# A change to a kernel

A Trainium2 kernel in Tile for eight cores. Each change is traced through the code before it is run; then its result is given, and at the end why.

## The inputs

From the reference program:

~~~python
kernel_name = 'mk_xattn_ffn_d1_seqx_r2_a79cbe'
~~~

The reference program's inputs, by name, type and shape, before any split over the cores:

~~~text
x: bfloat16 [16, 224, 512]
ctx_768: bfloat16 [16, 750, 384]
L0_xattn_Wq: bfloat16 [512, 512]
L0_xattn_bq: bfloat16 [512]
L0_xattn_Wk: bfloat16 [512, 384]
L0_xattn_bk: bfloat16 [512]
L0_xattn_Wv: bfloat16 [512, 384]
L0_xattn_bv: bfloat16 [512]
L0_xattn_Wo: bfloat16 [512, 512]
L0_xattn_bo: bfloat16 [512]
L0_ffn_w1: bfloat16 [8, 512, 256]
L0_ffn_b1: bfloat16 [8, 256]
L0_ffn_w2: bfloat16 [8, 256, 512]
L0_ffn_b2: bfloat16 [8, 512]
L0_ffn_centroids: bfloat16 [8, 512]
L0_ffn_w_route: bfloat16 [8, 512]
~~~

## The kernel

This version passes the check below.

~~~python
import math
from concourse import mybir
from concourse.libnrt import PhysicalAddress, get_dma_mask_from_physical, logical_to_physical_core_id
from concourse.masks import make_identity
F32 = mybir.dt.float32
BF = mybir.dt.bfloat16
AF = mybir.ActivationFunctionType
ALU = mybir.AluOpType
CORES = 8
NB = 2
T = 224
TP = 112
D = 512
C = 384
KV = 750
JT = 125
NJ = 6
H = 16
E = 8
SCALE = 1.0 / (32.0 ** 0.5)
EPS = 1e-5
def input_shard_spec():
    s = ("core_a", "core_b", "hbm")
    return {"x": (s, None, None), "ctx_768": (s, None, None)}
def kernel(tc, ins, outs):
    nc = tc.nc
    ins = {k: v[tuple(slice(None) for _ in v.shape)] for k, v in ins.items()}
    out = outs[0][:, :, :]
    x, ctx = ins["x"], ins["ctx_768"]
    Wq, Wk, Wv, Wo = (ins["L0_xattn_W" + c] for c in "qkvo")
    bq, bk, bv, bo = (ins["L0_xattn_b" + c] for c in "qkvo")
    w1, b1, w2, b2 = (ins["L0_ffn_" + c] for c in ("w1", "b1", "w2", "b2"))
    cent, wroute = ins["L0_ffn_centroids"], ins["L0_ffn_w_route"]
    from contextlib import ExitStack
    with ExitStack() as es:
        cp = es.enter_context(tc.sbuf_pool(name="const", bufs=1))
        wk2 = es.enter_context(tc.sbuf_pool(name="work", bufs=2))
        pp = es.enter_context(tc.sbuf_pool(name="probs", bufs=4))
        ps_s = es.enter_context(tc.psum_pool(name="ps_s", bufs=2))
        ps_o = es.enter_context(tc.psum_pool(name="ps_o", bufs=1))
        ps_g = es.enter_context(tc.psum_pool(name="ps_g", bufs=3))
        def gen(shape, dt=F32):
            return ps_g.tile(shape, dt, name="gen", tag="gen")
        xt = [cp.tile([TP, 2, D], BF, name=f"x{b}") for b in range(NB)]
        small = cp.tile([28, 128], BF, name="small")
        rt = cp.tile([2 * E, D], BF, name="rt")
        bo_b = cp.tile([TP, D], BF, name="bo_b")
        b2p = cp.tile([128, D], BF, name="b2p")
        w1s = cp.tile([128, 4, E, 256], BF, name="w1s")
        w2s = cp.tile([128, 16, D], BF, name="w2s")
        WqT = cp.tile([128, 4, D], BF, name="WqT")
        WkT = cp.tile([128, 3, D], BF, name="WkT")
        WvT = cp.tile([128, 3, D], BF, name="WvT")
        WoT = cp.tile([128, 4, D], BF, name="WoT")
        ctxT = [cp.tile([128, 3, 752], BF, name=f"ctxT{b}") for b in range(NB)]
        ctx_f = ctx.rearrange("b s c -> (b s) c")
        off = [0, 2]
        nc.scalar.dma_start(out=xt[0][:], in_=x[0].rearrange("(t p) d -> p t d", p=TP))
        nc.sync.dma_start_transpose(out=WkT[:], in_=Wk)
        nc.sync.dma_start_transpose(out=ctxT[0][:], in_=ctx_f[0:752, :])
        nc.sync.dma_start_transpose(out=WqT[:], in_=Wq)
        nc.sync.dma_start_transpose(out=WvT[:], in_=Wv)
        nc.scalar.dma_start(out=small[0:4, :], in_=bq.rearrange("(m p) -> m p", p=128))
        nc.scalar.dma_start(out=small[4:8, :], in_=bk.rearrange("(m p) -> m p", p=128))
        nc.scalar.dma_start(out=small[8:12, :], in_=bv.rearrange("(m p) -> m p", p=128))
        nc.scalar.dma_start(out=small[12:28, :], in_=b1.rearrange("e (h p) -> (e h) p", p=128))
        nc.sync.dma_start_transpose(out=ctxT[1][:], in_=ctx_f[748:1500, :])
        nc.sync.dma_start_transpose(out=WoT[:], in_=Wo)
        ident = cp.tile([128, 128], BF, name="ident")
        make_identity(nc, ident[:])
        mhalf = cp.tile([128, 1], F32, name="mhalf")
        nc.gpsimd.memset(mhalf[:], -0.5)
        econst = cp.tile([128, E], F32, name="econst")
        nc.gpsimd.memset(econst[:], math.e)
        Vaug = [cp.tile([JT, NJ, H, 33], BF, name=f"V{b}") for b in range(NB)]
        for b in range(NB):
            nc.gpsimd.memset(Vaug[b][:, :, :, 32:33], 1.0)
        attnT = [cp.tile([128, 4, T], BF, name=f"attnT{b}") for b in range(NB)]
        x1 = [cp.tile([TP, 2, D], F32, name=f"x1{b}") for b in range(NB)]
        x1nT = [cp.tile([128, 4, T], BF, name=f"x1nT{b}") for b in range(NB)]
        gp = [cp.tile([TP, 2, 128], BF, name=f"gp{b}") for b in range(NB)]
        gB = [cp.tile([128, E, T], BF, name=f"gB{b}") for b in range(NB)]
        gT = [cp.tile([128, T], BF, name=f"gT{b}") for b in range(NB)]
        pre = [cp.tile([128, 16, T], BF, name=f"pre{b}") for b in range(NB)]
        for b in range(NB):
            nc.gpsimd.memset(gp[b][:], 0.0)
        nc.gpsimd.memset(b2p[:], 0.0)
        def late_loads():
            nc.sync.dma_start(out=xt[1][:], in_=x[1].rearrange("(t p) d -> p t d", p=TP))
            nc.sync.dma_start(out=bo_b[:], in_=bo.rearrange("(o d) -> o d", o=1).to_broadcast([TP, D]))
            nc.sync.dma_start(out=rt[0:E, :], in_=cent)
            nc.sync.dma_start(out=rt[E:2 * E, :], in_=wroute)
            nc.sync.dma_start(out=b2p[0:E, :], in_=b2)
            for e in range(E):
                nc.sync.dma_start(out=w1s[:, :, e, :], in_=w1[e].rearrange("(k p) h -> p k h", p=128))
            for i in range(4):
                nc.sync.dma_start(out=w2s[:, 4 * i:4 * i + 4, :],
                                  in_=w2[2 * i:2 * i + 2].rearrange("e (h p) d -> p (e h) d", p=128))
        cols = cp.tile([128, 28], F32, name="cols")
        wr = cp.tile([128, 4, 16], BF, name="wr")
        def rsqrt(ap, n):
            nc.gpsimd.tensor_tensor(ap, ap, mhalf[:n, :], ALU.pow)
        def bias_cols():
            pt = gen([128, 28], BF)
            nc.tensor.transpose(pt[:], small[:], ident[:28, :28])
            nc.vector.tensor_copy(cols[:], pt[:])
        def route_weights():
            csq = cp.tile([E, D], F32, name="csq")
            cn = cp.tile([E, 1], F32, name="cn")
            nc.gpsimd.tensor_tensor(csq[:], rt[0:E, :], rt[0:E, :], ALU.mult)
            nc.vector.reduce_sum(cn[:], csq[:], axis=mybir.AxisListType.X)
            nc.vector.tensor_scalar(cn[:], cn[:], 1e-24, None, ALU.max)
            rsqrt(cn[:], E)
            nc.vector.tensor_scalar(rt[0:E, :], rt[0:E, :], cn[:], None, ALU.mult)
        def route_weights_T():
            pr = gen([128, 4, 16], BF)
            for k in range(4):
                nc.tensor.transpose(pr[:, k, :], rt[:, k * 128:(k + 1) * 128], ident[:16, :16])
            nc.vector.tensor_copy(wr[:], pr[:])
        def layernorm(src, dst, tag):
            st = wk2.tile([TP, 6], F32, name="st", tag="st" + tag)
            mv = wk2.tile([TP, 2], F32, name="mv", tag="mv" + tag)
            rs = wk2.tile([TP, 1], F32, name="rs", tag="rs" + tag)
            nc.vector.bn_stats(st[:], src)
            nc.vector.bn_aggr(mv[:], st[:])
            nc.vector.tensor_scalar(rs[:], mv[:, 1:2], EPS, None, ALU.add)
            rsqrt(rs[:], TP)
            nc.vector.tensor_scalar(dst, src, mv[:, 0:1], rs[:], ALU.subtract, ALU.mult)
            return mv, rs
        xb = [cp.tile([TP, 2, D], F32, name=f"xb{b}") for b in range(NB)]
        xnT = [cp.tile([128, 4, T], BF, name=f"xnT{b}") for b in range(NB)]
        QT = [cp.tile([128, 4, T], BF, name=f"QT{b}") for b in range(NB)]
        KT = [cp.tile([128, 4, KV], BF, name=f"KT{b}") for b in range(NB)]
        def transposes(src, n=4):
            p = gen([128, n, TP], BF)
            for k in range(n):
                nc.tensor.transpose(p[:, k, :], src[:, k * 128:(k + 1) * 128], ident[:TP, :TP])
            return p
        xn1 = [cp.tile([TP, 2, D], BF, name=f"xn1{b}") for b in range(NB)]
        def ln1_stats(b):
            for t in range(2):
                layernorm(xt[b][:, t, :], xn1[b][:, t, :], "1")
                nc.gpsimd.tensor_tensor(xb[b][:, t, :], xt[b][:, t, :], bo_b[:], ALU.add)
        def ln1_T(b, t):
            p = transposes(xn1[b][:, t, :])
            nc.vector.tensor_copy(xnT[b][:, :, t * TP:(t + 1) * TP], p[:])
        def qproj(b, m2):
            p = gen([128, 2, T])
            for i in range(2):
                m = m2 * 2 + i
                for k in range(4):
                    nc.tensor.matmul(p[:, i, :], lhsT=WqT[:, k, m * 128:(m + 1) * 128],
                                     rhs=xnT[b][:, k, :], start=(k == 0), stop=(k == 3))
            nc.vector.tensor_tensor(
                QT[b][:, m2 * 2:m2 * 2 + 2, :], p[:],
                cols[:, m2 * 2:m2 * 2 + 2].unsqueeze(2).to_broadcast([128, 2, T]), ALU.add)
        def kproj(b, g, h):
            p = gen([128, 375])
            for k in range(3):
                nc.tensor.matmul(p[:], lhsT=WkT[:, k, g * 128:(g + 1) * 128],
                                 rhs=ctxT[b][:, k, off[b] + h * 375:off[b] + (h + 1) * 375],
                                 start=(k == 0), stop=(k == 2))
            nc.vector.tensor_scalar(KT[b][:, g, h * 375:(h + 1) * 375], p[:],
                                    cols[:, 4 + g:5 + g], None, ALU.add)
        def vproj(b, j):
            p = gen([JT, D])
            for k in range(3):
                nc.tensor.matmul(p[:], lhsT=ctxT[b][:, k, off[b] + j * JT:off[b] + (j + 1) * JT],
                                 rhs=WvT[:, k, :], start=(k == 0), stop=(k == 2))
            nc.vector.tensor_copy(Vaug[b][:, j, :, 0:32], p[:].rearrange("p (h d) -> p h d", d=32))
        attn = [cp.tile([128, 2, D], BF, name=f"attn{b}") for b in range(NB)]
        def scores(b, g, r):
            pts = [ps_s.tile([JT, 2, 512], F32, name="s", tag="s") for _ in range(2)]
            for jj in range(2):
                j = r * 2 + jj
                for hh in range(4):
                    nc.tensor.matmul(pts[hh // 2][:, hh % 2, jj * T:(jj + 1) * T],
                                     lhsT=KT[b][32 * hh:32 * hh + 32, g, j * JT:(j + 1) * JT],
                                     rhs=QT[b][32 * hh:32 * hh + 32, g, :],
                                     start=True, stop=True)
            pbs = []
            for half in range(2):
                pb = pp.tile([JT, 2, 2, T], BF, name="pb", tag="pb")
                nc.scalar.activation(
                    pb[:], pts[half][:, :, 0:2 * T].rearrange("p h (j t) -> p h j t", t=T),
                    AF.Exp, scale=SCALE)
                pbs.append(pb)
            return pbs
        opool = {}
        def av(b, g, r, pbs):
            if r == 0:
                opool["o"] = ps_o.tile([128, 2, 4, 33], F32, name="o", tag="o")
            o = opool["o"]
            first = r == 0
            for half in range(2):
                for h2 in range(2):
                    hh = half * 2 + h2
                    for jj in range(2):
                        j = r * 2 + jj
                        for qt in range(2):
                            nc.tensor.matmul(o[:, qt, hh, :],
                                             lhsT=pbs[half][:, h2, jj, qt * 96:qt * 96 + 128],
                                             rhs=Vaug[b][:, j, g * 4 + hh, :],
                                             start=first, stop=(j == NJ - 1), skip_group_check=True)
                            first = False
            if r == 2:
                rc = wk2.tile([128, 2, 4], F32, name="rc", tag="rc")
                nc.vector.reciprocal(rc[:], o[:, :, :, 32])
                nc.vector.tensor_tensor(
                    attn[b][:, :, g * 128:(g + 1) * 128].rearrange("p q (h d) -> p q h d", d=32),
                    o[:, :, :, 0:32], rc[:].unsqueeze(3).to_broadcast([128, 2, 4, 32]), ALU.mult)
        def attn_T(b, g):
            p = gen([128, 2, 128], BF)
            for qt in range(2):
                nc.tensor.transpose(p[:, qt, :], attn[b][:, qt, g * 128:(g + 1) * 128], ident[:])
            nc.vector.tensor_scalar(attnT[b][:, g, 0:128], p[:, 0, :], cols[:, 8 + g:9 + g], None, ALU.add)
            nc.vector.tensor_scalar(attnT[b][:, g, 128:T], p[:, 1, 32:128], cols[:, 8 + g:9 + g], None, ALU.add)
        ln2 = {}
        def wo(b, t):
            p = gen([TP, D])
            for g in range(4):
                nc.tensor.matmul(p[:], lhsT=attnT[b][:, g, t * TP:(t + 1) * TP], rhs=WoT[:, g, :],
                                 start=(g == 0), stop=(g == 3))
            nc.vector.tensor_tensor(x1[b][:, t, :], p[:], xb[b][:, t, :], ALU.add)
            xn = wk2.tile([TP, D], BF, name="x1n", tag="x1n")
            ln2[b, t] = (xn, *layernorm(x1[b][:, t, :], xn[:], "2"))
        def x1n_T(b, t):
            p = transposes(ln2[b, t][0])
            nc.vector.tensor_copy(x1nT[b][:, :, t * TP:(t + 1) * TP], p[:])
        def logits(b, t):
            _, mv, rs = ln2[b, t]
            pl = gen([TP, 16])
            for k in range(4):
                nc.tensor.matmul(pl[:], lhsT=x1nT[b][:, k, t * TP:(t + 1) * TP], rhs=wr[:, k, :],
                                 start=(k == 0), stop=(k == 3))
            lg = wk2.tile([TP, 16], F32, name="lg", tag="lg")
            nc.vector.tensor_copy(lg[:], pl[:])
            inv = wk2.tile([TP, 1], F32, name="inv", tag="inv")
            nc.vector.tensor_tensor(inv[:], rs[:], rs[:], ALU.mult)
            nc.vector.tensor_scalar(inv[:], inv[:], mv[:, 1:2], float(D), ALU.mult, ALU.mult)
            nc.vector.tensor_scalar(inv[:], inv[:], 1e-24, None, ALU.max)
            rsqrt(inv[:], TP)
            l8 = wk2.tile([TP, E], F32, name="l8", tag="l8")
            nc.vector.scalar_tensor_tensor(l8[:], lg[:, 0:E], inv[:], lg[:, E:16], ALU.mult, ALU.add)
            m8 = wk2.tile([TP, E], F32, name="m8", tag="m8")
            nc.vector.max(m8[:], l8[:])
            lm = wk2.tile([TP, E], F32, name="lm", tag="lm")
            nc.vector.tensor_scalar(lm[:], l8[:], m8[:, 0:1], None, ALU.subtract)
            ex = wk2.tile([TP, E], F32, name="ex", tag="ex")
            nc.gpsimd.tensor_tensor(ex[:], econst[:TP, :], lm[:], ALU.pow)
            gm = wk2.tile([TP, E], F32, name="gm", tag="gm")
            sm = wk2.tile([TP, 1], F32, name="sm", tag="sm")
            nc.vector.scalar_tensor_tensor(gm[:], l8[:], m8[:, 1:2], ex[:], ALU.is_ge, ALU.mult, accum_out=sm[:])
            nc.vector.reciprocal(sm[:], sm[:])
            nc.vector.tensor_scalar(gp[b][:, t, 0:E], gm[:], sm[:], None, ALU.mult)
        def gates_T(b, t):
            p = gen([128, TP], BF)
            nc.tensor.transpose(p[:], gp[b][:, t, :], ident[:TP, :TP])
            nc.vector.tensor_copy(gT[b][:, t * TP:(t + 1) * TP], p[:])
        def gates_B(b, t):
            for e4 in range(2):
                p = gen([128, 4, TP])
                for e in range(4):
                    c = e4 * 4 + e
                    nc.tensor.matmul(p[:, e, :], lhsT=gp[b][:, t, c:c + 1].to_broadcast([TP, 128]),
                                     rhs=ident[:TP, :TP], start=True, stop=True)
                nc.vector.tensor_copy(gB[b][:, e4 * 4:e4 * 4 + 4, t * TP:(t + 1) * TP], p[:])
        def w1mm(b, e):
            p = gen([128, 2, T])
            for h in range(2):
                for k in range(4):
                    nc.tensor.matmul(p[:, h, :], lhsT=w1s[:, k, e, h * 128:(h + 1) * 128], rhs=x1nT[b][:, k, :],
                                     start=(k == 0), stop=(k == 3))
            return p
        def gate_mul(b, e):
            nc.vector.tensor_tensor(pre[b][:, 2 * e:2 * e + 2, :], pre[b][:, 2 * e:2 * e + 2, :],
                                    gB[b][:, e:e + 1, :].to_broadcast([128, 2, T]), ALU.mult)
        def ffn1_early(b, e):
            p = w1mm(b, e)
            nc.vector.tensor_tensor(
                pre[b][:, 2 * e:2 * e + 2, :], p[:],
                cols[:, 12 + 2 * e:14 + 2 * e].unsqueeze(2).to_broadcast([128, 2, T]), ALU.add)
        def gelu_early(b, n):
            for q in range(16 // n):
                sl = slice(q * n, (q + 1) * n)
                nc.scalar.activation(pre[b][:, sl, :], pre[b][:, sl, :], AF.Gelu)
                for e in range(q * n // 2, (q + 1) * n // 2):
                    gate_mul(b, e)
        def ffn1(b, e):
            p = w1mm(b, e)
            for h in range(2):
                kt = 2 * e + h
                nc.scalar.activation(pre[b][:, kt, :], p[:, h, :], AF.Gelu, bias=cols[:, 12 + kt:13 + kt])
        def ffn2(b, t, dst, c0=0, c1=D):
            p = gen([TP, c1 - c0])
            for k in range(16):
                nc.tensor.matmul(p[:], lhsT=pre[b][:, k, t * TP:(t + 1) * TP], rhs=w2s[:, k, c0:c1],
                                 start=(k == 0), stop=False)
            nc.tensor.matmul(p[:], lhsT=gT[b][:, t * TP:(t + 1) * TP], rhs=b2p[:, c0:c1], start=False, stop=True)
            nc.vector.tensor_tensor(dst, p[:], x1[b][:, t, c0:c1], ALU.add)
        HC = D // 2
        y = [cp.tile([TP, 2, D], BF, name="y0"), cp.tile([TP, D], BF, name="y1"),
             cp.tile([TP, HC], BF, name="y2"), cp.tile([TP, HC], BF, name="y3")]
        rv = [cp.tile([TP, CORES, 2, D], BF, name="rv0"), cp.tile([TP, CORES, D], BF, name="rv1"),
              cp.tile([TP, CORES, HC], BF, name="rv2"), cp.tile([TP, CORES, HC], BF, name="rv3")]
        ET = mybir.EngineType
        with tc.manual_schedule(engines={ET.PE, ET.Activation, ET.SP}):
            late_loads()
            bias_cols()
            ln1_stats(0)
            kproj(0, 0, 0)
            kproj(0, 0, 1)
            kproj(0, 1, 0)
            ln1_T(0, 0)
            ln1_T(0, 1)
            kproj(0, 1, 1)
            qproj(0, 0)
            pend = scores(0, 0, 0)
            route_weights()
            ln1_stats(1)
            fill = []
            fill.append([lambda: vproj(0, 0), lambda: vproj(0, 1)])
            fill.append([lambda: vproj(0, 2), lambda: vproj(0, 3)])
            fill.append([lambda: vproj(0, 4), lambda: vproj(0, 5)])
            fill.append([lambda: qproj(0, 1), lambda: kproj(0, 2, 0)])
            fill.append([lambda: kproj(0, 2, 1), lambda: ln1_T(1, 0)])
            fill.append([lambda: kproj(0, 3, 0), lambda: kproj(0, 3, 1)])
            fill.append([lambda: ln1_T(1, 1), lambda: qproj(1, 0)])
            fill.append([lambda: qproj(1, 1), lambda: kproj(1, 0, 0)])
            fill.append([lambda: kproj(1, 0, 1), lambda: vproj(1, 0)])
            fill.append([lambda: vproj(1, 1), lambda: vproj(1, 2)])
            fill.append([lambda: route_weights_T(), lambda: vproj(1, 3), lambda: attn_T(0, 0)])
            fill.append([lambda: vproj(1, 4), lambda: vproj(1, 5), lambda: attn_T(0, 1)])
            fill.append([lambda: kproj(1, 1, 0), lambda: kproj(1, 1, 1), lambda: attn_T(0, 2)])
            fill.append([lambda: attn_T(0, 3), lambda: wo(0, 0), lambda: wo(0, 1)])
            fill.append([lambda: kproj(1, 2, 0), lambda: kproj(1, 2, 1)])
            fill.append([lambda: x1n_T(0, 0), lambda: x1n_T(0, 1), lambda: kproj(1, 3, 0)])
            fill.append([lambda: logits(0, 0), lambda: logits(0, 1), lambda: ffn1_early(0, 0)])
            fill.append([lambda: kproj(1, 3, 1), lambda: ffn1_early(0, 1)])
            fill.append([lambda: gates_B(0, 0), lambda: gates_T(0, 0), lambda: ffn1_early(0, 2)])
            fill.append([lambda: gates_B(0, 1), lambda: gates_T(0, 1), lambda: ffn1_early(0, 3)])
            fill.append([lambda: ffn1_early(0, 4)])
            fill.append([lambda: ffn1_early(0, 5)])
            fill.append([lambda: ffn1_early(0, 6)])
            fill.append([lambda: ffn1_early(0, 7)])
            rounds = [(b, g, r) for b in range(NB) for g in range(4) for r in range(3)]
            for i, rd in enumerate(rounds):
                for f in fill[i]:
                    f()
                nxt = scores(*rounds[i + 1]) if i + 1 < len(rounds) else None
                av(*rd, pend)
                pend = nxt
                if i == 20:
                    attn_T(1, 0)
                    attn_T(1, 1)
            gelu_early(0, 4)
            attn_T(1, 2)
            attn_T(1, 3)
            wo(1, 0)
            wo(1, 1)
            ffn2(0, 0, y[0][:, 0, :])
            x1n_T(1, 0)
            x1n_T(1, 1)
            ffn2(0, 1, y[0][:, 1, :])
            logits(1, 0)
            logits(1, 1)
            ffn1(1, 0)
            ffn1(1, 1)
            gates_B(1, 0)
            gates_B(1, 1)
            gates_T(1, 0)
            gates_T(1, 1)
            gate_mul(1, 0)
            gate_mul(1, 1)
            for e in range(2, E):
                ffn1(1, e)
                gate_mul(1, e)
            ffn2(1, 0, y[1][:])
            ffn2(1, 1, y[2][:], 0, HC)
            ffn2(1, 1, y[3][:], HC, D)
        ov = out.rearrange("(r b) (t p) d -> b t p r d", b=2, p=TP)
        with tc.collective(replica_groups=[list(range(8))], shared_outs=[t[:] for t in rv], sems=4) as cc:
            for arm in tc.SwitchCoreId([ET.Pool, ET.SP], n=128):
                me = arm.logical
                rank = me % CORES
                base = me - rank
                def phys(r):
                    return logical_to_physical_core_id(base + r, arm.node_id_4)
                dst = PhysicalAddress.from_phys(phys(0), node_id=arm.node_id_4)
                mask = get_dma_mask_from_physical(phys(rank), phys(0))
                for i in range(4):
                    cc.remote_dma(rv[i][:, rank], y[i][:], remote_sem=cc.sems[i],
                                  pid=dst.pnc, routing_id=dst.rid, dma_engine_mask=mask)
                if rank == 0:
                    n = sum(bin(get_dma_mask_from_physical(phys(r), phys(0))).count("1") for r in range(CORES))
                    for i in range(4):
                        cc.wait_inc(cc.sems[i], n, acquire=[rv[i][:]])
                    for t in range(2):
                        nc.sync.dma_start(out=ov[0, t], in_=rv[0][:, :, t, :])
                    nc.sync.dma_start(out=ov[1, 0], in_=rv[1][:])
                    nc.sync.dma_start(out=ov[1, 1][:, :, 0:HC], in_=rv[2][:])
                    nc.sync.dma_start(out=ov[1, 1][:, :, HC:D], in_=rv[3][:])
~~~

## The check

Each version is built for the chip and then run in the instruction-level simulator with its race detector on. The run must end, and the outputs must be finite and agree with the reference within bounds. A version can fail by a data race, a semaphore race, a deadlock, NaN or inf, wrong values, a read of memory that it has not written, or a refusal by the build. The simulator fills memory that was never written with NaN and refuses most reads of bytes that still belong to an earlier tile. Tile gives a tile its slot at its first write; tiles of one tag take their slots in the order in which the code first writes them, while other ready work may be reordered; a deadlock over slots is found when the kernel is built.

## Change 1, to the kernel above

~~~diff
--- before.py
+++ after.py
@@ -1,5 +1,5 @@
 import math
-from concourse import mybir
+from concourse import bass, mybir
 from concourse.libnrt import PhysicalAddress, get_dma_mask_from_physical, logical_to_physical_core_id
 from concourse.masks import make_identity
 F32 = mybir.dt.float32
@@ -19,11 +19,13 @@
 E = 8
 SCALE = 1.0 / (32.0 ** 0.5)
 EPS = 1e-5
+RMIN, RMAX = 1e-25, 1e25
 def input_shard_spec():
     s = ("core_a", "core_b", "hbm")
     return {"x": (s, None, None), "ctx_768": (s, None, None)}
 def kernel(tc, ins, outs):
     nc = tc.nc
+    ET = mybir.EngineType
     ins = {k: v[tuple(slice(None) for _ in v.shape)] for k, v in ins.items()}
     out = outs[0][:, :, :]
     x, ctx = ins["x"], ins["ctx_768"]
@@ -35,6 +37,7 @@
     with ExitStack() as es:
         cp = es.enter_context(tc.sbuf_pool(name="const", bufs=1))
         wk2 = es.enter_context(tc.sbuf_pool(name="work", bufs=2))
+        fb = es.enter_context(tc.sbuf_pool(name="fb", bufs=1))
         pp = es.enter_context(tc.sbuf_pool(name="probs", bufs=4))
         ps_s = es.enter_context(tc.psum_pool(name="ps_s", bufs=2))
         ps_o = es.enter_context(tc.psum_pool(name="ps_o", bufs=1))
@@ -68,9 +71,9 @@
         nc.sync.dma_start_transpose(out=WoT[:], in_=Wo)
         ident = cp.tile([128, 128], BF, name="ident")
         make_identity(nc, ident[:])
-        mhalf = cp.tile([128, 1], F32, name="mhalf")
+        mhalf = cp.tile([128, 2], F32, name="mhalf")
         nc.gpsimd.memset(mhalf[:], -0.5)
-        econst = cp.tile([128, E], F32, name="econst")
+        econst = cp.tile([128, 2, E], F32, name="econst")
         nc.gpsimd.memset(econst[:], math.e)
         Vaug = [cp.tile([JT, NJ, H, 33], BF, name=f"V{b}") for b in range(NB)]
         for b in range(NB):
@@ -99,47 +102,61 @@
         cols = cp.tile([128, 28], F32, name="cols")
         wr = cp.tile([128, 4, 16], BF, name="wr")
         def rsqrt(ap, n):
-            nc.gpsimd.tensor_tensor(ap, ap, mhalf[:n, :], ALU.pow)
+            nc.gpsimd.tensor_tensor(ap, ap, mhalf[:n, 0:1], ALU.pow)
         def bias_cols():
             pt = gen([128, 28], BF)
             nc.tensor.transpose(pt[:], small[:], ident[:28, :28])
             nc.vector.tensor_copy(cols[:], pt[:])
-        def route_weights():
-            csq = cp.tile([E, D], F32, name="csq")
-            cn = cp.tile([E, 1], F32, name="cn")
+        csq = cp.tile([E, D], BF, name="csq")
+        cn = cp.tile([E, 1], F32, name="cn")
+        def route_a():
             nc.gpsimd.tensor_tensor(csq[:], rt[0:E, :], rt[0:E, :], ALU.mult)
+        def route_b():
             nc.vector.reduce_sum(cn[:], csq[:], axis=mybir.AxisListType.X)
             nc.vector.tensor_scalar(cn[:], cn[:], 1e-24, None, ALU.max)
             rsqrt(cn[:], E)
+        def route_c():
             nc.vector.tensor_scalar(rt[0:E, :], rt[0:E, :], cn[:], None, ALU.mult)
         def route_weights_T():
             pr = gen([128, 4, 16], BF)
             for k in range(4):
                 nc.tensor.transpose(pr[:, k, :], rt[:, k * 128:(k + 1) * 128], ident[:16, :16])
             nc.vector.tensor_copy(wr[:], pr[:])
-        def layernorm(src, dst, tag):
-            st = wk2.tile([TP, 6], F32, name="st", tag="st" + tag)
-            mv = wk2.tile([TP, 2], F32, name="mv", tag="mv" + tag)
-            rs = wk2.tile([TP, 1], F32, name="rs", tag="rs" + tag)
-            nc.vector.bn_stats(st[:], src)
-            nc.vector.bn_aggr(mv[:], st[:])
-            nc.vector.tensor_scalar(rs[:], mv[:, 1:2], EPS, None, ALU.add)
-            rsqrt(rs[:], TP)
-            nc.vector.tensor_scalar(dst, src, mv[:, 0:1], rs[:], ALU.subtract, ALU.mult)
-            return mv, rs
+        def ln_stats(b, src, tag):
+            mv = cp.tile([TP, 2, 2], F32, name=f"mv{tag}{b}")
+            rs = cp.tile([TP, 2], F32, name=f"rs{tag}{b}")
+            def stat(t):
+                st = wk2.tile([TP, 6], F32, name="st", tag="st")
+                nc.vector.bn_stats(st[:], src[:, t, :])
+                nc.vector.bn_aggr(mv[:, t, :], st[:])
+            def rstd(t0, t1):
+                nc.vector.tensor_scalar(rs[:, t0:t1], mv[:, t0:t1, 1], EPS, None, ALU.add)
+                nc.gpsimd.tensor_tensor(rs[:, t0:t1], rs[:, t0:t1], mhalf[:TP, 0:t1 - t0], ALU.pow)
+            return mv, rs, stat, rstd
         xb = [cp.tile([TP, 2, D], F32, name=f"xb{b}") for b in range(NB)]
         xnT = [cp.tile([128, 4, T], BF, name=f"xnT{b}") for b in range(NB)]
         QT = [cp.tile([128, 4, T], BF, name=f"QT{b}") for b in range(NB)]
         KT = [cp.tile([128, 4, KV], BF, name=f"KT{b}") for b in range(NB)]
-        def transposes(src, n=4):
-            p = gen([128, n, TP], BF)
+        def transposes(src, n=4, p=None):
+            if p is None:
+                p = gen([128, n, TP], BF)
             for k in range(n):
                 nc.tensor.transpose(p[:, k, :], src[:, k * 128:(k + 1) * 128], ident[:TP, :TP])
             return p
         xn1 = [cp.tile([TP, 2, D], BF, name=f"xn1{b}") for b in range(NB)]
-        def ln1_stats(b):
+        ln1 = [ln_stats(b, xt[b], "a") for b in range(NB)]
+        def ln1_a(b):
+            _, _, stat, rstd = ln1[b]
+            stat(0)
+            stat(1)
+            rstd(0, 2)
+        def ln1_b(b):
+            mv, rs, _, _ = ln1[b]
             for t in range(2):
-                layernorm(xt[b][:, t, :], xn1[b][:, t, :], "1")
+                nc.vector.tensor_scalar(xn1[b][:, t, :], xt[b][:, t, :], mv[:, t, 0:1], rs[:, t:t + 1],
+                                        ALU.subtract, ALU.mult)
+        def resid(b):
+            for t in range(2):
                 nc.gpsimd.tensor_tensor(xb[b][:, t, :], xt[b][:, t, :], bo_b[:], ALU.add)
         def ln1_T(b, t):
             p = transposes(xn1[b][:, t, :])
@@ -187,6 +204,68 @@
                 pbs.append(pb)
             return pbs
         opool = {}
+        rcs = [cp.tile([128, 4, 2, 4], F32, name=f"rcs{b}") for b in range(NB)]
+        cnt = [cp.tile([128, 2], BF, name=f"cnt{b}") for b in range(NB)]
+        scr = cp.tile([128, 32], F32, name="scr")
+        nok = [cp.tile([1, 1], mybir.dt.int32, name=f"nok{b}") for b in range(NB)]
+        ones = cp.tile([128, 128], BF, name="ones")
+        nc.gpsimd.memset(ones[:], 1.0)
+        hmask = cp.tile([128, 4], F32, name="hmask")
+        nc.gpsimd.memset(hmask[:], 0.0)
+        for hh in range(4):
+            nc.gpsimd.memset(hmask[32 * hh:32 * hh + 32, hh:hh + 1], 1.0)
+        def guard_count(b):
+            fl = rcs[b][:].rearrange("p g q h -> p (g q h)")
+            nc.vector.tensor_scalar(scr[:], fl, RMIN, 0.0, ALU.is_ge, ALU.add, accum_out=cnt[b][:, 0:1])
+            nc.vector.tensor_scalar(scr[:], fl, RMAX, 0.0, ALU.is_le, ALU.add, accum_out=cnt[b][:, 1:2])
+        def guard_sum(b):
+            p = gen([128, 2])
+            nc.tensor.matmul(p[:], lhsT=ones[:], rhs=cnt[b][:], start=True, stop=True)
+            with nc.allow_low_precision("exact small integer counts"):
+                nc.vector.tensor_reduce(nok[b][:], p[0:1, :], axis=mybir.AxisListType.X, op=ALU.add)
+        def fallback(b):
+            ev = nc.values_load(nok[b][:], engines=[ET.PE, ET.Activation, ET.DVE, ET.Pool, ET.SP])
+            with tc.If(ev < 2 * 128 * 32):
+                af = fb.tile([TP, 2, D], BF, name="af", tag="af")
+                with tc.For_i(0, 4) as g:
+                    with tc.For_i(0, 4) as hh:
+                        qm = fb.tile([128, T], BF, name="qm", tag="qm")
+                        nc.vector.tensor_scalar(
+                            qm[:], QT[b][:].rearrange("p g t -> p (g t)")[:, bass.ds(g * T, T)],
+                            hmask[:, bass.ds(hh, 1)], None, ALU.mult)
+                        for t in range(2):
+                            s = ps_s.tile([TP, 2, 512], F32, name="s", tag="s")
+                            for c in range(2):
+                                nc.tensor.matmul(
+                                    s[:, c, 0:375], lhsT=qm[:, t * TP:(t + 1) * TP],
+                                    rhs=KT[b][:].rearrange("p g j -> p (g j)")[:, bass.ds(g * KV + c * 375, 375)],
+                                    start=True, stop=True)
+                            m = fb.tile([TP, 1], F32, name="m", tag="m")
+                            nc.vector.tensor_reduce(m[:], s[:, :, 0:375], axis=mybir.AxisListType.XY, op=ALU.max)
+                            nc.vector.tensor_scalar(m[:], m[:], -SCALE, None, ALU.mult)
+                            pf = fb.tile([TP, KV], BF, name="pf", tag="pf")
+                            nc.scalar.activation(pf[:].rearrange("p (c j) -> p c j", c=2), s[:, :, 0:375],
+                                                 AF.Exp, bias=m[:], scale=SCALE)
+                            pT = ps_s.tile([JT, NJ, TP], BF, name="pT", tag="s")
+                            for j in range(NJ):
+                                nc.tensor.transpose(pT[:, j, :], pf[:, j * JT:(j + 1) * JT], ident[:TP, :TP])
+                            pTs = fb.tile([JT, NJ, TP], BF, name="pTs", tag="pTs")
+                            nc.vector.tensor_copy(pTs[:], pT[:])
+                            o = ps_s.tile([TP, 33], F32, name="of", tag="s")
+                            for j in range(NJ):
+                                nc.tensor.matmul(
+                                    o[:], lhsT=pTs[:, j, :],
+                                    rhs=Vaug[b][:].rearrange("p j h d -> p j (h d)")[
+                                        :, j, bass.ds((g * 4 + hh) * 33, 33)],
+                                    start=(j == 0), stop=(j == NJ - 1))
+                            r1 = fb.tile([TP, 1], F32, name="r1", tag="r1")
+                            nc.vector.reciprocal(r1[:], o[:, 32:33])
+                            nc.vector.tensor_scalar(af[:, t, bass.ds((g * 4 + hh) * 32, 32)], o[:, 0:32],
+                                                    r1[:], None, ALU.mult)
+                for t in range(2):
+                    p = transposes(af[:, t, :], p=ps_s.tile([128, 4, TP], BF, name="aT", tag="s"))
+                    nc.vector.tensor_tensor(attnT[b][:, :, t * TP:(t + 1) * TP], p[:],
+                                            cols[:, 8:12].unsqueeze(2).to_broadcast([128, 4, TP]), ALU.add)
         def av(b, g, r, pbs):
             if r == 0:
                 opool["o"] = ps_o.tile([128, 2, 4, 33], F32, name="o", tag="o")
@@ -204,55 +283,66 @@
                                              start=first, stop=(j == NJ - 1), skip_group_check=True)
                             first = False
             if r == 2:
-                rc = wk2.tile([128, 2, 4], F32, name="rc", tag="rc")
-                nc.vector.reciprocal(rc[:], o[:, :, :, 32])
+                rc = rcs[b][:, g]
+                nc.vector.reciprocal(rc, o[:, :, :, 32])
                 nc.vector.tensor_tensor(
                     attn[b][:, :, g * 128:(g + 1) * 128].rearrange("p q (h d) -> p q h d", d=32),
-                    o[:, :, :, 0:32], rc[:].unsqueeze(3).to_broadcast([128, 2, 4, 32]), ALU.mult)
+                    o[:, :, :, 0:32], rc.unsqueeze(3).to_broadcast([128, 2, 4, 32]), ALU.mult)
         def attn_T(b, g):
             p = gen([128, 2, 128], BF)
             for qt in range(2):
                 nc.tensor.transpose(p[:, qt, :], attn[b][:, qt, g * 128:(g + 1) * 128], ident[:])
             nc.vector.tensor_scalar(attnT[b][:, g, 0:128], p[:, 0, :], cols[:, 8 + g:9 + g], None, ALU.add)
             nc.vector.tensor_scalar(attnT[b][:, g, 128:T], p[:, 1, 32:128], cols[:, 8 + g:9 + g], None, ALU.add)
-        ln2 = {}
-        def wo(b, t):
-            p = gen([TP, D])
+        ln2 = [ln_stats(b, x1[b], "b") for b in range(NB)]
+        x1n = xn1
+        inv = [cp.tile([TP, 2], F32, name=f"inv{b}") for b in range(NB)]
+        lg = [cp.tile([TP, 2, 16], F32, name=f"lg{b}") for b in range(NB)]
+        l8 = [cp.tile([TP, 2, E], F32, name=f"l8{b}") for b in range(NB)]
+        m8 = [cp.tile([TP, 2, E], F32, name=f"m8{b}") for b in range(NB)]
+        ex = [cp.tile([TP, 2, E], F32, name=f"ex{b}") for b in range(NB)]
+        sm = [cp.tile([TP, 2], F32, name=f"sm{b}") for b in range(NB)]
+        def wo(b, t, p):
             for g in range(4):
-                nc.tensor.matmul(p[:], lhsT=attnT[b][:, g, t * TP:(t + 1) * TP], rhs=WoT[:, g, :],
+                nc.tensor.matmul(p, lhsT=attnT[b][:, g, t * TP:(t + 1) * TP], rhs=WoT[:, g, :],
                                  start=(g == 0), stop=(g == 3))
-            nc.vector.tensor_tensor(x1[b][:, t, :], p[:], xb[b][:, t, :], ALU.add)
-            xn = wk2.tile([TP, D], BF, name="x1n", tag="x1n")
-            ln2[b, t] = (xn, *layernorm(x1[b][:, t, :], xn[:], "2"))
+            nc.vector.tensor_tensor(x1[b][:, t, :], p, xb[b][:, t, :], ALU.add)
+            ln2[b][2](t)
+        def ln2_rstd(b, t0, t1):
+            ln2[b][3](t0, t1)
+        def ln2_norm(b, t):
+            mv, rs, _, _ = ln2[b]
+            nc.vector.tensor_scalar(x1n[b][:, t, :], x1[b][:, t, :], mv[:, t, 0:1], rs[:, t:t + 1],
+                                    ALU.subtract, ALU.mult)
         def x1n_T(b, t):
-            p = transposes(ln2[b, t][0])
+            p = transposes(x1n[b][:, t, :])
             nc.vector.tensor_copy(x1nT[b][:, :, t * TP:(t + 1) * TP], p[:])
+        def invnorm(b):
+            mv, rs, _, _ = ln2[b]
+            nc.vector.tensor_tensor(inv[b][:], rs[:], rs[:], ALU.mult)
+            nc.vector.tensor_tensor(inv[b][:], inv[b][:], mv[:, :, 1], ALU.mult)
+            nc.vector.tensor_scalar(inv[b][:], inv[b][:], float(D), 1e-24, ALU.mult, ALU.max)
+            nc.gpsimd.tensor_tensor(inv[b][:], inv[b][:], mhalf[:TP, :], ALU.pow)
         def logits(b, t):
-            _, mv, rs = ln2[b, t]
             pl = gen([TP, 16])
             for k in range(4):
                 nc.tensor.matmul(pl[:], lhsT=x1nT[b][:, k, t * TP:(t + 1) * TP], rhs=wr[:, k, :],
                                  start=(k == 0), stop=(k == 3))
-            lg = wk2.tile([TP, 16], F32, name="lg", tag="lg")
-            nc.vector.tensor_copy(lg[:], pl[:])
-            inv = wk2.tile([TP, 1], F32, name="inv", tag="inv")
-            nc.vector.tensor_tensor(inv[:], rs[:], rs[:], ALU.mult)
-            nc.vector.tensor_scalar(inv[:], inv[:], mv[:, 1:2], float(D), ALU.mult, ALU.mult)
-            nc.vector.tensor_scalar(inv[:], inv[:], 1e-24, None, ALU.max)
-            rsqrt(inv[:], TP)
-            l8 = wk2.tile([TP, E], F32, name="l8", tag="l8")
-            nc.vector.scalar_tensor_tensor(l8[:], lg[:, 0:E], inv[:], lg[:, E:16], ALU.mult, ALU.add)
-            m8 = wk2.tile([TP, E], F32, name="m8", tag="m8")
-            nc.vector.max(m8[:], l8[:])
-            lm = wk2.tile([TP, E], F32, name="lm", tag="lm")
-            nc.vector.tensor_scalar(lm[:], l8[:], m8[:, 0:1], None, ALU.subtract)
-            ex = wk2.tile([TP, E], F32, name="ex", tag="ex")
-            nc.gpsimd.tensor_tensor(ex[:], econst[:TP, :], lm[:], ALU.pow)
-            gm = wk2.tile([TP, E], F32, name="gm", tag="gm")
-            sm = wk2.tile([TP, 1], F32, name="sm", tag="sm")
-            nc.vector.scalar_tensor_tensor(gm[:], l8[:], m8[:, 1:2], ex[:], ALU.is_ge, ALU.mult, accum_out=sm[:])
-            nc.vector.reciprocal(sm[:], sm[:])
-            nc.vector.tensor_scalar(gp[b][:, t, 0:E], gm[:], sm[:], None, ALU.mult)
+            nc.vector.tensor_copy(lg[b][:, t, :], pl[:])
+        def gates_a(b):
+            for t in range(2):
+                nc.vector.scalar_tensor_tensor(l8[b][:, t, :], lg[b][:, t, 0:E], inv[b][:, t:t + 1],
+                                               lg[b][:, t, E:16], ALU.mult, ALU.add)
+                nc.vector.max(m8[b][:, t, :], l8[b][:, t, :])
+                nc.vector.tensor_scalar(ex[b][:, t, :], l8[b][:, t, :], m8[b][:, t, 0:1], None, ALU.subtract)
+            nc.gpsimd.tensor_tensor(ex[b][:], econst[:TP, :, :], ex[b][:], ALU.pow)
+        def gates_b(b):
+            for t in range(2):
+                nc.vector.scalar_tensor_tensor(ex[b][:, t, :], l8[b][:, t, :], m8[b][:, t, 1:2], ex[b][:, t, :],
+                                               ALU.is_ge, ALU.mult, accum_out=sm[b][:, t:t + 1])
+            nc.vector.reciprocal(sm[b][:], sm[b][:])
+            for t in range(2):
+                nc.vector.tensor_scalar(gp[b][:, t, 0:E], ex[b][:, t, :], sm[b][:, t:t + 1], None, ALU.mult)
         def gates_T(b, t):
             p = gen([128, TP], BF)
             nc.tensor.transpose(p[:], gp[b][:, t, :], ident[:TP, :TP])
@@ -265,84 +355,86 @@
                     nc.tensor.matmul(p[:, e, :], lhsT=gp[b][:, t, c:c + 1].to_broadcast([TP, 128]),
                                      rhs=ident[:TP, :TP], start=True, stop=True)
                 nc.vector.tensor_copy(gB[b][:, e4 * 4:e4 * 4 + 4, t * TP:(t + 1) * TP], p[:])
-        def w1mm(b, e):
-            p = gen([128, 2, T])
+        def w1mm(b, e, p):
             for h in range(2):
                 for k in range(4):
                     nc.tensor.matmul(p[:, h, :], lhsT=w1s[:, k, e, h * 128:(h + 1) * 128], rhs=x1nT[b][:, k, :],
                                      start=(k == 0), stop=(k == 3))
-            return p
-        def gate_mul(b, e):
-            nc.vector.tensor_tensor(pre[b][:, 2 * e:2 * e + 2, :], pre[b][:, 2 * e:2 * e + 2, :],
-                                    gB[b][:, e:e + 1, :].to_broadcast([128, 2, T]), ALU.mult)
+        def gate_mul(b, e, eng):
+            eng.tensor_tensor(pre[b][:, 2 * e:2 * e + 2, :], pre[b][:, 2 * e:2 * e + 2, :],
+                              gB[b][:, e:e + 1, :].to_broadcast([128, 2, T]), ALU.mult)
         def ffn1_early(b, e):
-            p = w1mm(b, e)
+            p = gen([128, 2, T])
+            w1mm(b, e, p)
             nc.vector.tensor_tensor(
                 pre[b][:, 2 * e:2 * e + 2, :], p[:],
                 cols[:, 12 + 2 * e:14 + 2 * e].unsqueeze(2).to_broadcast([128, 2, T]), ALU.add)
-        def gelu_early(b, n):
-            for q in range(16 // n):
-                sl = slice(q * n, (q + 1) * n)
-                nc.scalar.activation(pre[b][:, sl, :], pre[b][:, sl, :], AF.Gelu)
-                for e in range(q * n // 2, (q + 1) * n // 2):
-                    gate_mul(b, e)
-        def ffn1(b, e):
-            p = w1mm(b, e)
+        def gelu_early(b, e0, e1):
+            nc.scalar.activation(pre[b][:, 2 * e0:2 * e1, :], pre[b][:, 2 * e0:2 * e1, :], AF.Gelu)
+        def gelu_psum(b, e, p):
             for h in range(2):
                 kt = 2 * e + h
                 nc.scalar.activation(pre[b][:, kt, :], p[:, h, :], AF.Gelu, bias=cols[:, 12 + kt:13 + kt])
-        def ffn2(b, t, dst, c0=0, c1=D):
-            p = gen([TP, c1 - c0])
-            for k in range(16):
-                nc.tensor.matmul(p[:], lhsT=pre[b][:, k, t * TP:(t + 1) * TP], rhs=w2s[:, k, c0:c1],
-                                 start=(k == 0), stop=False)
-            nc.tensor.matmul(p[:], lhsT=gT[b][:, t * TP:(t + 1) * TP], rhs=b2p[:, c0:c1], start=False, stop=True)
-            nc.vector.tensor_tensor(dst, p[:], x1[b][:, t, c0:c1], ALU.add)
+        def ffn2_mm(b, t, p, k0, k1, c0=0, c1=D):
+            if k0 == 0:
+                nc.tensor.matmul(p, lhsT=gT[b][:, t * TP:(t + 1) * TP], rhs=b2p[:, c0:c1], start=True, stop=False)
+            for k in range(k0, k1):
+                nc.tensor.matmul(p, lhsT=pre[b][:, k, t * TP:(t + 1) * TP], rhs=w2s[:, k, c0:c1],
+                                 start=False, stop=(k == 15))
+        def ffn2_out(b, t, p, dst, c0=0, c1=D):
+            nc.vector.tensor_tensor(dst, p, x1[b][:, t, c0:c1], ALU.add)
         HC = D // 2
         y = [cp.tile([TP, 2, D], BF, name="y0"), cp.tile([TP, D], BF, name="y1"),
              cp.tile([TP, HC], BF, name="y2"), cp.tile([TP, HC], BF, name="y3")]
         rv = [cp.tile([TP, CORES, 2, D], BF, name="rv0"), cp.tile([TP, CORES, D], BF, name="rv1"),
               cp.tile([TP, CORES, HC], BF, name="rv2"), cp.tile([TP, CORES, HC], BF, name="rv3")]
-        ET = mybir.EngineType
-        with tc.manual_schedule(engines={ET.PE, ET.Activation, ET.SP}):
+        with tc.manual_schedule(engines={ET.PE, ET.Activation, ET.SP, ET.DVE, ET.Pool}):
             late_loads()
             bias_cols()
-            ln1_stats(0)
+            ln1_a(0)
             kproj(0, 0, 0)
+            ln1_b(0)
             kproj(0, 0, 1)
             kproj(0, 1, 0)
+            kproj(0, 1, 1)
             ln1_T(0, 0)
             ln1_T(0, 1)
-            kproj(0, 1, 1)
             qproj(0, 0)
+            vproj(0, 0)
             pend = scores(0, 0, 0)
-            route_weights()
-            ln1_stats(1)
-            fill = []
-            fill.append([lambda: vproj(0, 0), lambda: vproj(0, 1)])
-            fill.append([lambda: vproj(0, 2), lambda: vproj(0, 3)])
-            fill.append([lambda: vproj(0, 4), lambda: vproj(0, 5)])
-            fill.append([lambda: qproj(0, 1), lambda: kproj(0, 2, 0)])
-            fill.append([lambda: kproj(0, 2, 1), lambda: ln1_T(1, 0)])
-            fill.append([lambda: kproj(0, 3, 0), lambda: kproj(0, 3, 1)])
-            fill.append([lambda: ln1_T(1, 1), lambda: qproj(1, 0)])
-            fill.append([lambda: qproj(1, 1), lambda: kproj(1, 0, 0)])
-            fill.append([lambda: kproj(1, 0, 1), lambda: vproj(1, 0)])
-            fill.append([lambda: vproj(1, 1), lambda: vproj(1, 2)])
-            fill.append([lambda: route_weights_T(), lambda: vproj(1, 3), lambda: attn_T(0, 0)])
-            fill.append([lambda: vproj(1, 4), lambda: vproj(1, 5), lambda: attn_T(0, 1)])
-            fill.append([lambda: kproj(1, 1, 0), lambda: kproj(1, 1, 1), lambda: attn_T(0, 2)])
-            fill.append([lambda: attn_T(0, 3), lambda: wo(0, 0), lambda: wo(0, 1)])
-            fill.append([lambda: kproj(1, 2, 0), lambda: kproj(1, 2, 1)])
-            fill.append([lambda: x1n_T(0, 0), lambda: x1n_T(0, 1), lambda: kproj(1, 3, 0)])
-            fill.append([lambda: logits(0, 0), lambda: logits(0, 1), lambda: ffn1_early(0, 0)])
-            fill.append([lambda: kproj(1, 3, 1), lambda: ffn1_early(0, 1)])
-            fill.append([lambda: gates_B(0, 0), lambda: gates_T(0, 0), lambda: ffn1_early(0, 2)])
-            fill.append([lambda: gates_B(0, 1), lambda: gates_T(0, 1), lambda: ffn1_early(0, 3)])
-            fill.append([lambda: ffn1_early(0, 4)])
-            fill.append([lambda: ffn1_early(0, 5)])
-            fill.append([lambda: ffn1_early(0, 6)])
-            fill.append([lambda: ffn1_early(0, 7)])
+            hold = {}
+            def fl(*fs):
+                return list(fs)
+            def c(f, *a):
+                return lambda: f(*a)
+            def g512():
+                return gen([TP, D])[:]
+            fill = [
+                fl(c(vproj, 0, 1)),
+                fl(c(vproj, 0, 2), c(vproj, 0, 3)),
+                fl(c(vproj, 0, 4), c(vproj, 0, 5)),
+                fl(c(qproj, 0, 1), c(kproj, 0, 2, 0)),
+                fl(c(kproj, 0, 2, 1), c(ln1_a, 1), c(resid, 0)),
+                fl(c(kproj, 0, 3, 0), c(ln1_b, 1), c(kproj, 0, 3, 1), c(route_a), c(resid, 1)),
+                fl(c(ln1_T, 1, 0), c(ln1_T, 1, 1), c(qproj, 1, 0), c(route_b)),
+                fl(c(qproj, 1, 1), c(kproj, 1, 0, 0), c(route_c)),
+                fl(c(kproj, 1, 0, 1), c(vproj, 1, 0), c(route_weights_T)),
+                fl(c(vproj, 1, 1), c(vproj, 1, 2)),
+                fl(c(vproj, 1, 3), c(vproj, 1, 4)),
+                fl(c(vproj, 1, 5), c(kproj, 1, 1, 0), c(attn_T, 0, 0), c(attn_T, 0, 1)),
+                fl(c(kproj, 1, 1, 1), c(guard_count, 0), c(attn_T, 0, 2), c(attn_T, 0, 3), c(guard_sum, 0)),
+                fl(c(kproj, 1, 2, 0), c(kproj, 1, 2, 1), c(fallback, 0)),
+                fl(lambda: wo(0, 0, g512()), lambda: wo(0, 1, g512()), c(ln2_rstd, 0, 0, 2)),
+                fl(c(kproj, 1, 3, 0), c(ln2_norm, 0, 0), c(ln2_norm, 0, 1), c(invnorm, 0)),
+                fl(c(kproj, 1, 3, 1), c(x1n_T, 0, 0), c(x1n_T, 0, 1)),
+                fl(c(ffn1_early, 0, 0), c(logits, 0, 0), c(logits, 0, 1), c(gates_a, 0)),
+                fl(c(ffn1_early, 0, 1)),
+                fl(c(ffn1_early, 0, 2), c(gates_b, 0)),
+                fl(c(gates_B, 0, 0), c(gates_B, 0, 1), c(gates_T, 0, 0), c(gates_T, 0, 1)),
+                fl(c(ffn1_early, 0, 3)),
+                fl(c(ffn1_early, 0, 4), c(attn_T, 1, 0), c(attn_T, 1, 1)),
+                fl(c(ffn1_early, 0, 5), c(attn_T, 1, 2)),
+            ]
             rounds = [(b, g, r) for b in range(NB) for g in range(4) for r in range(3)]
             for i, rd in enumerate(rounds):
                 for f in fill[i]:
@@ -350,34 +442,72 @@
                 nxt = scores(*rounds[i + 1]) if i + 1 < len(rounds) else None
                 av(*rd, pend)
                 pend = nxt
-                if i == 20:
-                    attn_T(1, 0)
-                    attn_T(1, 1)
-            gelu_early(0, 4)
-            attn_T(1, 2)
+            def s2(shape):
+                return ps_s.tile(shape, F32, name="s", tag="s")
+            guard_count(1)
+            gelu_early(0, 0, 2)
+            p6 = gen([128, 2, T])
+            w1mm(0, 6, p6)
+            gate_mul(0, 0, nc.gpsimd)
+            guard_sum(1)
             attn_T(1, 3)
-            wo(1, 0)
-            wo(1, 1)
-            ffn2(0, 0, y[0][:, 0, :])
+            p7 = gen([128, 2, T])
+            w1mm(0, 7, p7)
+            gelu_early(0, 2, 4)
+            fallback(1)
+            pw = s2([TP, 2, 512])
+            wo(1, 0, pw[:, 0, :])
+            ln2_rstd(1, 0, 1)
+            gate_mul(0, 1, nc.gpsimd)
+            gate_mul(0, 2, nc.gpsimd)
+            gelu_early(0, 4, 6)
+            gelu_psum(0, 6, p6)
+            gelu_psum(0, 7, p7)
+            wo(1, 1, pw[:, 1, :])
+            ln2_norm(1, 0)
+            ln2_rstd(1, 1, 2)
+            py = s2([TP, 2, 512])
+            gate_mul(0, 3, nc.vector)
+            ffn2_mm(0, 0, py[:, 0, :], 0, 8)
+            ln2_norm(1, 1)
+            gate_mul(0, 4, nc.vector)
+            gate_mul(0, 5, nc.vector)
             x1n_T(1, 0)
+            gate_mul(0, 6, nc.vector)
+            gate_mul(0, 7, nc.vector)
+            invnorm(1)
+            ffn2_mm(0, 0, py[:, 0, :], 8, 16)
+            ffn2_out(0, 0, py[:, 0, :], y[0][:, 0, :])
             x1n_T(1, 1)
-            ffn2(0, 1, y[0][:, 1, :])
             logits(1, 0)
+            ffn2_mm(0, 1, py[:, 1, :], 0, 4)
             logits(1, 1)
-            ffn1(1, 0)
-            ffn1(1, 1)
-            gates_B(1, 0)
-            gates_B(1, 1)
-            gates_T(1, 0)
-            gates_T(1, 1)
-            gate_mul(1, 0)
-            gate_mul(1, 1)
-            for e in range(2, E):
-                ffn1(1, e)
-                gate_mul(1, e)
-            ffn2(1, 0, y[1][:])
-            ffn2(1, 1, y[2][:], 0, HC)
-            ffn2(1, 1, y[3][:], HC, D)
+            gates_a(1)
+            ffn2_mm(0, 1, py[:, 1, :], 4, 16)
+            ffn2_out(0, 1, py[:, 1, :], y[0][:, 1, :])
+            gates_b(1)
+            for e in range(E):
+                if e % 2 == 0:
+                    pe = s2([128, 2, 512])
+                pv = pe[:, e % 2, 0:2 * T].rearrange("p (h t) -> p h t", t=T)
+                w1mm(1, e, pv)
+                gelu_psum(1, e, pv)
+                if e == 1:
+                    for t in range(2):
+                        gates_B(1, t)
+                        gates_T(1, t)
+                    gate_mul(1, 0, nc.vector)
+                if e >= 1:
+                    gate_mul(1, e, nc.vector)
+            p = g512()
+            ffn2_mm(1, 0, p, 0, 16)
+            ffn2_out(1, 0, p, y[1][:])
+            p = gen([TP, HC])[:]
+            ffn2_mm(1, 1, p, 0, 16, 0, HC)
+            ffn2_out(1, 1, p, y[2][:], 0, HC)
+            p = gen([TP, HC])[:]
+            ffn2_mm(1, 1, p, 0, 16, HC, D)
+            ffn2_out(1, 1, p, y[3][:], HC, D)
         ov = out.rearrange("(r b) (t p) d -> b t p r d", b=2, p=TP)
         with tc.collective(replica_groups=[list(range(8))], shared_outs=[t[:] for t in rv], sems=4) as cc:
             for arm in tc.SwitchCoreId([ET.Pool, ET.SP], n=128):
~~~

### Trace

1. The diff, in order.
   - `bass` import, `RMIN/RMAX`, `ET` moved up, new SBUF pool `fb` (bufs=1).
   - `mhalf` to [128,2], `econst` to [128,2,8], `rsqrt` takes column 0.
   - `route_weights` split into a/b/c; `csq` becomes bf16.
   - `layernorm` becomes `ln_stats` with persistent `mv`, `rs`; `transposes` can take a given `p`; `ln1_a/ln1_b/resid`.
   - Guard: `rcs`, `cnt`, `scr`, `nok`, `ones`, `hmask`, `guard_count`, `guard_sum`, and `fallback` with `tc.If` and two `For_i`, using tag "s".
   - `av` writes `rcs[b][:, g]`.
   - `wo`, LN2, `invnorm`, `logits`, gates are reworked, with `invnorm` and the gates batched over t; `x1n = xn1`.
   - `w1mm`, `ffn2_mm`, `ffn2_out` take a given PSUM view; the bias matmul goes first; `gate_mul` takes an engine.
   - Manual order now also covers DVE and Pool; new `fill`, new tail with `pw`, `py`, `pe`, `p6`, `p7`.

2. Space. Old large SBUF items per partition: x 4096, small 256, rt/bo_b/b2p 3072, w1s and w2s 32768, four transposed weights 14336, ctxT 9024, ident 256, V 12672, attnT 3584, x1 8192, x1nT 3584, gp 1024, gB 7168, gT 896, pre 14336, xb 8192, xnT and QT 7168, KT 12000, xn1 and attn 8192, y 4096, rv 32768, pb 7168. That is about 195,000 bytes. `csq` adds 1024, and `fb` adds af 2048, qm 448, pf 1500, pTs 1344 plus small ones. The guard and gate tiles add about 1.5 KB, so the total is near 203,000. The limit the Trainium skill's SBUF page gives is about 208 KiB, so about 9 KB remain. PSUM: "s" is 2 banks × 2, "o" 1, "gen" 3, total 8. No PSUM pool grew.

3. LN shapes. `rs[:, 0:2]` from `mv[:, 0:2, 1]` is [112,2] to [112,2], and pow with `mhalf[:TP, 0:2]` matches. In the tail, `rstd(0,1)` and `rstd(1,2)` use one column each. `invnorm(1)` reads both columns and is written after both. Each `mv[:, t, :]` is written by `bn_aggr` before `rstd`. Closed.

4. Does `x1n = xn1` overwrite a live value? `xn1[0]` is last read by `ln1_T(0,*)` before the rounds, and `ln2_norm(0,*)` is in fill 15. `xn1[1]` is read in fill 6 and rewritten in the tail. Tile tracks that as a write after read.

5. The fill list has 24 entries for 24 rounds. Producers before consumers:
   - Round 0: `av` needs V j=0,1: `vproj(0,0)` before the loop, `vproj(0,1)` in fill 0.
   - `scores(0,1,0)` at i=2: KT g=1 complete before the loop. `scores(0,2,0)` at i=5: `qproj(0,1)` in 3, kproj in 3 and 4. `scores(0,3,0)` at i=8: kproj in 5.
   - `scores(1,0,0)` at i=11: qproj 6, kproj 7 and 8. `scores(1,1,0)` at i=14: kproj 11 and 12. `scores(1,2,0)` at i=17: 13. `scores(1,3,0)` at i=20: 15 and 16.
   - V for batch 1 is complete in fill 11; first use i=12.
   - `attn_T(0,3)` in 12 follows `av(0,3,2)` at i=11. `attn_T(1,2)` in 23 follows i=20; `attn_T(1,3)` follows the loop.
   - route a, b, c, T are in 5, 6, 7, 8; logits in 17. `resid(0)` in 4, `wo(0)` in 14.
   - gates: a in 17, b in 19, B/T in 20.
   All are in order.

6. Guard. `rcs[b]` has 4·2·4 = 32 values on 128 partitions, all written by the four r==2 rounds. All 128 rows of `o` are real queries (96:224 overlaps 0:128). The denominators are sums of exps over 750 keys, so a reciprocal between 1e-25 and 1e25 is expected. Each count is 32, exact in bf16. Whether the accumulator uses the second op or plain addition, `ALU.add` with 0.0 gives 32. The ones matmul gives 4096 per column in fp32, and the reduce gives 8192. `ev < 2 * 128 * 32` is 8192 < 8192, false, so the fallback is skipped.

7. Is `accum_out=cnt[b]` in bf16 refused as low-precision accumulation? The int32 `tensor_reduce` is wrapped in `allow_low_precision`; the two `tensor_scalar` calls are not. The printed lines do not show whether the check reaches `accum_out`, and the Trainium skill does not say. It states fp32 compute in VectorE, and the written value 32 is exact. This stays a build risk without a closing line.

8. Fallback build legality. `qm` is [128,224], with the three other heads zeroed by `hmask[:, bass.ds(hh, 1)]`; flat offsets `g*T` and `g*KV + c*375` stay inside 896 and 3000. `s[:, c, 0:375]` is one bank each. `pT` is 6·112·2 = 1344 bytes, inside a bank, with even, 4-byte aligned runs. V offset (g*4+hh)*33 reaches 495+33 = 528, the row end. Only `m` serves as bias, fp32. PSUM is read by DVE and ACT only. Slots: `s` dies at the exp, then `pT`, then `of`, so two suffice. `af` is fully written over 16 heads × 32 columns × 2 t.

9. Live tiles over the `If`. At fill 13 the pending `pb` tiles and the `o` accumulator are live, but the scores tiles ended at their exps. At `fallback(1)`, `p6` and `p7` are live in gen and the fallback takes only "s". `nok[b]` is written by `guard_sum` before the load.

10. Gen slots in the tail: `p6` takes one, `guard_sum` a second, `attn_T(1,3)` a third, then `p7`. Would `p7` need `p6`'s slot, whose `gelu_psum(0, 6, p6)` lies behind `fallback(1)`? Slots come from a free pool, and the guard tile's reader is earlier on DVE, so `p7` takes that slot. The next gen, `x1n_T(1, 0)`, comes after both `gelu_psum` calls. No cycle.

11. Tag "s" in the tail: `pw` and `py` hold the two slots. `pe` for e=0 needs `pw`, last read in `wo(1,1)`'s add, earlier. `pe` for e=2 needs `py`, last read by `ffn2_out(0,1)`, earlier. For e=4 it reuses the slot of e=0, read by ACT at e=0,1. Fine.

12. PSUM banks. `pe[:, e % 2, 0:448]` stays in a bank. The two h groups in it are sequential, so the second `start` clears bits of a finished group only. `ffn2_mm(0,0)` is split 0–8 and 8–16 around `x1n_T`, whose output is another bank, and `py[:,1,:]` is not started until `py[:,0,:]` has stopped. The PSUM page's rule on two groups open in one bank is therefore kept. `start=True` sits only on the gT matmul, and gT is fully written with padded rows zero from `gp`.

13. Gating. Batch 0: e=0,1,2 on Pool, 3..7 on DVE, each once, each after its gelu; k 0..8 needs e 0..3, k 8..16 the rest. Batch 1: at e=1 gate_mul 0 and 1, then one per e. Pool touches only SBUF (`pre`, `gB`). Cross-core reads by Pool are same-partition.

14. Five engines in hand order: with every producer traced before its consumer and slots free by then, no backward wait exists. bf16 `csq` perturbs a sum of 512 squares by rounding that mostly averages out, far below the bf16 weights' own error.

15. Forecast. No dataflow, slot or bank fault was found. The riskiest new access is the slot of `p7` beside the live `p6` over `fallback(1)`, closed by the earlier `tensor_reduce` in `guard_sum(1)` that frees a gen slot. What stays open is the builder's view of the bf16 `accum_out` and of control flow inside the manual schedule. A pass is the likelier result, with a build refusal as the next one.

Verdict before the run: it passes the check (chance of passing: 75 in 100).

### Result

The version passed the check.

## Why change 1 passed

A near version deadlocked:

~~~text
concourse.bass_interp.DeadlockException: Deadlock detected!
Tile gen_1597 (needed by I-1561, BassTileConditionalBlock from kernel.py::227) is waiting for a slot of tag 'gen' (without tag= or offset=, a tile's tag is its name) of pool 'ps_g' (bufs=3); only 2 of that tag's slots are held (by gen_1528, gen_1546), but this control-flow block can't start until as many are free as its body uses.
If the tiles on a line above must be live at the same time, raise bufs= for their tag or give some of them another tag.
Core 0, ins I-1656, InstMatmult from kernel.py::306 deadlocked waiting for instruction I-1648, InstTensorTensor from kernel.py::266 to complete in instruction I-1656
[cut]
~~~

From that version to this one (the hunks that bear on the fault; one other is left out):

~~~diff
--- before.py
+++ after.py
@@ -138,6 +138,7 @@
         QT = [cp.tile([128, 4, T], BF, name=f"QT{b}") for b in range(NB)]
         KT = [cp.tile([128, 4, KV], BF, name=f"KT{b}") for b in range(NB)]
-        def transposes(src, n=4):
-            p = gen([128, n, TP], BF)
+        def transposes(src, n=4, p=None):
+            if p is None:
+                p = gen([128, n, TP], BF)
             for k in range(n):
                 nc.tensor.transpose(p[:, k, :], src[:, k * 128:(k + 1) * 128], ident[:TP, :TP])
@@ -246,10 +247,10 @@
                             nc.scalar.activation(pf[:].rearrange("p (c j) -> p c j", c=2), s[:, :, 0:375],
                                                  AF.Exp, bias=m[:], scale=SCALE)
-                            pT = gen([JT, NJ, TP], BF)
+                            pT = ps_s.tile([JT, NJ, TP], BF, name="pT", tag="s")
                             for j in range(NJ):
                                 nc.tensor.transpose(pT[:, j, :], pf[:, j * JT:(j + 1) * JT], ident[:TP, :TP])
                             pTs = fb.tile([JT, NJ, TP], BF, name="pTs", tag="pTs")
                             nc.vector.tensor_copy(pTs[:], pT[:])
-                            o = gen([TP, 33])
+                            o = ps_s.tile([TP, 33], F32, name="of", tag="s")
                             for j in range(NJ):
                                 nc.tensor.matmul(
@@ -263,5 +264,5 @@
                                                     r1[:], None, ALU.mult)
                 for t in range(2):
-                    p = transposes(af[:, t, :])
+                    p = transposes(af[:, t, :], p=ps_s.tile([128, 4, TP], BF, name="aT", tag="s"))
                     nc.vector.tensor_tensor(attnT[b][:, :, t * TP:(t + 1) * TP], p[:],
                                             cols[:, 8:12].unsqueeze(2).to_broadcast([128, 4, TP]), ALU.add)
~~~

The place most likely to break is slot supply for the fallback's conditional block. It is traced while `p6` and `p7` hold `gen` slots: `p6 = gen([128, 2, T])` and `p7 = gen([128, 2, T])` come before `fallback(1)`, and their readers `gelu_psum(0, 6, p6)` and `gelu_psum(0, 7, p7)` after it. The message states the rule: a control-flow block cannot start until as many slots of a tag are free as its body uses.

In the near version the body drew `pT`, `o` and the transposes' `p` from `gen`, with bufs=3. Two slots were held. In the printed order `p6` and `p7` are the only `gen` tiles whose readers come after a fallback, so the two holders are those. The block could not start, and under the manual order their releasing Gelus stand behind it.

Here those three draw from `ps_s` with `tag="s"`, and `transposes(..., p=...)` skips its own `gen` tile, so the body uses no `gen` slot. Tag "s" is free at that point: the last scores tiles end at their Exp inside `scores`, and `pw = s2([TP, 2, 512])` is first written after the block. At `fallback(0)` the next `scores` call likewise follows it.

The branch is not taken on normal data: 4096 per column sums to 8192, which is not below `2 * 128 * 32`.

On a chip. No chip run of this version is shown, and a pass in the simulator leaves that open.

The trace in hindsight. The forecast was right. Step 9 decided it, with "the fallback takes only "s"". Steps 8 and 10 support it, though step 8 judged two slots enough from tile lifetimes inside the body and did not ask what a block needs free before it starts. Step 15 is right that the earlier `tensor_reduce` frees a `gen` slot for `p7`, but it is wrong to take that as closing the risk over `fallback(1)`. The near version's diff shows no change to that reduce, and it deadlocked on the block's own demand for `gen` slots; what closes that risk is `tag="s"` in the fallback. Step 14 has the same gap: it argues from producers and free slots, and does not count what a block needs before it starts. Step 2's total was a rough sum. The pass settles step 7's doubt over the bf16 `accum_out` and step 15's over control flow inside the manual schedule, for build and simulator. The arithmetic of the fallback's body is not run if the counts are normal.

To carry over. When a conditional block is added to a hand-ordered Tile schedule, count per tag the slots its body uses and the tiles held across it whose readers come after it; together they must fit in bufs.
